# A change to a kernel

A Trainium2 kernel in raw Bass for eight cores. Each change is traced through the code before it is run; then its result is given, and at the end why.

## The inputs

From the reference program:

~~~python
kernel_name = 'mk_early_fusion_d1_tok_img256_7d6ab7'
~~~

The reference program's inputs, by name, type and shape, before any split over the cores:

~~~text
x: float32 [4, 256, 64, 64]
txt: float32 [4, 512, 256]
L0_tok_bases: float32 [256, 3]
L0_tok_W_spline: float32 [256, 768]
L0_tok_b_spline: float32 [256]
L0_tok_W_base: float32 [256, 256]
L0_tok_b_base: float32 [256]
L0_attn_t: float32 [4]
L0_attn_w_qkv: float32 [256, 384]
L0_attn_mem_kv: float32 [2, 4, 32, 4]
L0_attn_w_out: float32 [128, 256]
L0_attn_b_out: float32 [256]
L0_attn_g_out: float32 [256]
L0_attn_g_pre: float32 [256]
L0_ffn_W_ih: float32 [1024, 256]
L0_ffn_W_hh: float32 [1024, 256]
L0_ffn_b_ih: float32 [1024]
L0_ffn_b_hh: float32 [1024]
L0_ffn_W_lin: float32 [2, 256]
L0_ffn_b_lin: float32 [2]
L0_ffn_fw_att: float32 [1, 256]
L0_ffn_bw_att: float32 [1, 256]
~~~

## The kernel

This version passes the check below. Parts that the changes do not touch are left out, as marked.

~~~python
import concourse.bass as bass
from concourse import mybir
from contextlib import ExitStack
F32 = mybir.dt.float32
F16 = mybir.dt.float16
I32 = mybir.dt.int32
ALU = mybir.AluOpType
ACT = mybir.ActivationFunctionType
AX = mybir.AxisListType
CORES = 8
P = 128
E = 256
HALVES = E // P
HEADS, DH, MEM = 4, 32, 4
NB = 3
CH = 256
TPC = CH // P
LN_EPS = 1e-5
NORM_MIN = 1e-12
ROOT_E = float(E) ** 0.5
W_SCALE = 2.0 ** 9
H_SCALE = 2.0 ** 10
GATE_SCALE = W_SCALE * H_SCALE
SEGMENTS = 72
WARM = 56
GROUP = 3
COLS_X = SEGMENTS + 2
JOINT_TOL = 2.0 ** -17
GATES = (2, 0, 1, 3)
def reach(engine, semaphore, value):
    if value > 0:
        engine.wait_ge(semaphore, value)
G2 = 2
COLS = SEGMENTS * GROUP
X_PARTS = ((1, 0), (0, 0), (0, 1))
X_BLOCKS = [(half, pair, g) for half in range(HALVES) for pair in range(2) for g in range(G2)]
X_WORK = [(*b, kc, wp, xp) for b in X_BLOCKS for kc in range(HALVES) for wp, xp in X_PARTS]
def gate_view(bank):
    return bank[:, 0:G2 * COLS].rearrange("p (g t k) -> p g t k", g=G2, t=GROUP)
def x_product(pe, bank, wih, xr, work, l0, k0, segs, first):
    half, pair, g, kc, wp, xp = work
    return pe.matmul(gate_view(bank)[:, g, :, segs], wih[:, wp, kc, half * 4 + pair * 2 + g, :],
                     xr[:, xp, kc, l0:l0 + GROUP, k0 + segs.start:k0 + segs.stop],
                     start=(first and g == 0 and kc == 0 and (wp, xp) == X_PARTS[0]), stop=False, skip_group_check=True)
def token_phase(nc, keep, args):
    (x, txt, bases, w_spline, b_spline, w_base, b_base, w_qkv, mem_k, mem_v, w_out, b_out, g_out, g_pre,
     w_ih, w_hh, b_ih, b_hh) = args
    rows, xr_words, xr, hid, ident, ones = [keep[k] for k in ("rows", "xr_words", "xr", "hid", "ident", "ones")]
    wih, whh = keep["wih"], keep["whh"]
    T = x.shape[1] + txt.shape[0]
    CI, CT = x.shape[1] // CH, txt.shape[0] // CH
    C = CI + CT
    ORDER = [*range(CI, C), *range(CI)]
    WIDE = 4
    WC = WIDE * P
    N = T // WC
    AHEAD = 3
    assert N * WC == T
    EARLY = N - 2
    BLOCKS = [N - 1, *range(N - 1)]
    FIRST = EARLY * WC // CH
    COPIES = "ssvsvsvvv"
    assert CT * CH == WC and len(COPIES) == N
    with ExitStack() as ctx:
        def sb(name, shape, dt=F32):
            return ctx.enter_context(nc.sbuf_tensor(name, shape, dt))
        def sem(name):
            return ctx.enter_context(nc.semaphore(name))
        wsp = sb("wsp", [P, 2, NB, HALVES, E], F16)
        wba = sb("wba", [P, HALVES, E])
        wqkv = sb("wqkv", [P, 2, HALVES, 3 * P], F16)
# ... lines 72 to 89 left out
        ones16 = sb("ones16", [P, P], F16)
# ... lines 91 to 108 left out
        unT = sb("unT", [P, 2, HALVES * CH], F16)
# ... lines 110 to 123 left out
        wminus = [sb(f"wminus{i}", [P, WIDE]) for i in range(2)]
        wshift = [sb(f"wshift{i}", [P, WIDE]) for i in range(2)]
        wvar = sb("wvar", [P, WIDE])
        wrstd = [sb(f"wrstd{i}", [P, WIDE]) for i in range(2)]
        bank = keep["bank"]
        p_tok = bank[0:2]
        p_uT, p_k, p_q, p_v, p_qT, p_c = bank[2:8]
        p_eT = bank[0:2]
        p_mem = bank[2]
        p_y, p_yg = bank[0:2], bank[2:4]
        p_wT = [[bank[4], bank[5]], [bank[6], bank[7]]]
        squares = sb("squares", [P, WIDE, E])
        wun_both = sb("wun_both", [P, 2, WIDE, E])
# ... lines 137 to 143 left out
        v_all = xr_words[:, 0:T].rearrange("p (t d) -> p t d", d=P)
# ... lines 145 to 180 left out
        scale_ready = sem("scale_ready")
        un_ready = sem("un_ready")
        s_ready = sem("s_ready")
        uT_psum = sem("uT_psum")
        uT_ready = sem("uT_ready")
        k_psum = sem("k_psum")
        q_psum = sem("q_psum")
        v_psum = sem("v_psum")
        k_kept = sem("k_kept")
        v_kept = sem("v_kept")
        kstep = sem("kstep")
        qstep = sem("qstep")
        qs_ready = sem("qs_ready")
        q_exp = sem("q_exp")
        qn_ready = sem("qn_ready")
# ... lines 196 to 237 left out
        PARTS = ((1, 0), (0, 0), (0, 1))
        SPLINES = (NB - 1, *range(NB - 1))
        POOL_NB = NB - 1
        STEPS = 5
        SPLIT = 2 * HALVES * STEPS
        def chunk(c, width=CH):
            return slice(c * width, (c + 1) * width)
        def tiles(c, per=TPC):
            return slice(c * per, (c + 1) * per)
        LSEG = T // SEGMENTS
        KSEG = WC // LSEG
        assert KSEG * LSEG == WC
        def xr_cols(part, h, j):
            return xr[:, part, h, 0:LSEG, 1 + j * KSEG:1 + (j + 1) * KSEG]
        def by_segment(p_w):
            return p_w[:].rearrange("p (k l) -> p l k", l=LSEG)
        def slot(c):
            return 1 if c == C - 1 else 0
        def slots(c):
            return slice(slot(c) * TPC, (slot(c) + 1) * TPC)
        def copied(n):
            return (eT_act if COPIES[n] == "s" else eT_dve), COPIES[:n + 1].count(COPIES[n])
        def load_text(eng, c):
            eng.dma_start(rows[:, tiles(c), :], txt[chunk(c - CI), :].rearrange("(t p) d -> p t d", p=P))\
                .then_inc(txt_in[c - CI], 16)
        block = ctx.enter_context(nc.Block())
        @block.sync
        def _(sp):
            def load_x(k):
                reach(sp, silu_ready, k - 1)
                reach(sp, spline_ready, (k - 1) * NB)
                sp.dma_start(xc[k % 2][:], x[:, chunk(k)].rearrange("(h p) n -> p h n", p=P)).then_inc(x_in[k % 2], 16)
            sp.dma_start(hbase[:], bases).then_inc(hbase_in, 16)
            load_x(0)
            for j in SPLINES:
                sp.dma_start(wsp32[:, j], w_spline[:, j]).then_inc(wsp_in[j], 16)
            sp.dma_start(gpre[:], g_pre).then_inc(wqkv_in, 16)
            load_text(sp, CI)
            sp.dma_start(wba[:], w_base).then_inc(wba_in, 16)
            sp.dma_start(wqkv32, w_qkv).then_inc(wqkv_in, 16)
            for dst, src in ((bias_rows[0:1, 0, :], b_spline), (bias_rows[0:1, 1, :], b_base)):
                sp.dma_start(dst, src).then_inc(bias_rows_in, 16)
            load_x(1)
            load_text(sp, CI + 1)
            load_x(2)
            sp.dma_start(staged[:, 1], w_ih).then_inc(lstm_in, 16)
            sp.dma_start(wlast, w_ih[P - 1:P, HALVES - 1].rearrange("o m c -> o (m c)").broadcast_to([P, 8 * P]))\
                .then_inc(lstm_in, 16)
            sp.dma_start(hh_bias[:], b_hh).then_inc(lstm_in, 16)
            sp.wait_ge(wqkv_ready, HALVES)
            sp.dma_start(gate_bias, b_ih).then_inc(lstm_in, 16)
            load_x(3)
            sp.dma_start(staged[:, 0], w_hh).then_inc(whh_in, 16)
            for dst, src in ((wo, w_out), (mk, mem_k), (mv, mem_v), (bo, b_out.broadcast_to([P, E])),
                             (go, g_out.broadcast_to([P, E]))):
                sp.dma_start(dst[:], src).then_inc(weights_in, 16)
            for k in range(4, CI):
                load_x(k)
                if k == 7:
                    sp.wait_ge(bias_sum, 1)
                    sp.wait_ge(last_out, HALVES)
                    sp.dma_start(staged[P - 1:P, 1, HALVES - 1].rearrange("o m c -> o (m c)"), gate_bias)\
                        .then_inc(bias_in, 16)
        @block.gpsimd
        def _(pool):
# ... lines 303 to 307 left out
            pool.memset(w_row[:], W_SCALE).then_inc(consts, 1)
            pool.memset(ones16[:], 1.0).then_inc(consts, 1)
            pool.wait_ge(consts, 7)
            pool.affine_select(out=ident[:], in_=ident[:], compare_op=ALU.not_equal, fill=1.0, base=0,
# ... lines 312 to 316 left out
            def last_feature_out(k):
                pool.wait_ge(lstm_in, 4 * 16)
                w = staged[:, 1, k].rearrange("p m c -> p (m c)")
                pool.tensor_tensor(w, w, wlast, ALU.subtract).then_inc(last_out, 1)
# ... lines 321 to 338 left out
            def splines_low(k):
                reach(pool, tok_psum, k - 1)
                for n, j in enumerate(SPLINES):
                    if n > 0:
                        pool.wait_ge(spline_ready, k * NB + n + 1)
                        pool.tensor_tensor(spl_parts[k % 2][:, 1, j], spl[:, j], spl_parts[k % 2][:, 0, j], ALU.subtract)\
                            .then_inc(low_pool, 1)
# ... lines 346 to 348 left out
            def norm_powers(c):
                pool.wait_ge(roots_in, 2 * c + 2)
                pool.tensor_tensor(proot[slot(c)][:], vroot[slot(c)][:], expo[:], ALU.pow).then_inc(roots, 1)
            def residual_rows(c):
                pool.wait_ge(un_ready, c + 1)
                pool.wait_ge(scale_ready, 2 * c + 2)
                for t in range(TPC):
                    row = rows[:, ORDER[c] * TPC + t, :]
                    pool.tensor_scalar(row, row, sone[c % 2][:, t:t + 1], smean[c % 2][:, t:t + 1], ALU.mult, ALU.add)\
                        .then_inc(s_ready, 1)
# ... lines 359 to 405 left out
                    reach(pool, h1_ready, k - 1)
                    pool.tensor_tensor(rn[k % 2][:], sumsq[k % 3][:], root_expo[:], ALU.pow).then_inc(rn_ready, 1)
        @block.scalar
        def _(act):
            def rows_high(c):
                act.wait_ge(uT_psum, c + 1)
                reach(act, v_psum, c)
                act.activation(unT[:, 0], p_uT[:], ACT.Copy).then_inc(uhi_ready, 1)
            def splines(k, c):
                act.wait_ge(x_in[k % 2], 16 * (k // 2 + 1))
                reach(act, tok_psum, k - 1)
                reach(act, silu_ready, k)
                act.activation(slu[k % 2][:], xc[k % 2][:], ACT.Tanh, scale=0.5).then_inc(tanh_ready, 1)
                for n, j in enumerate(SPLINES):
                    reach(act, *((spl_low, k) if n == 0 else (low_pool, k * POOL_NB)))
                    for h in range(HALVES):
                        for dst in (spl[:, j, h, :], spl_parts[k % 2][:, 0, j, h, :]):
                            ins = act.activation(dst, xc[k % 2][:, h, :], ACT.Tanh, scale=hbase[:, h, j:j + 1])
                    ins.then_inc(spline_ready, 1)
                    if n == 0 and c >= 0:
                        rows_high(c)
# ... lines 427 to 430 left out
            act.wait_ge(wba_in, 16)
            act.activation(wba[:], wba[:], ACT.Copy, scale=0.5 * W_SCALE).then_inc(wba_ready, 1)
            act.wait_ge(gpre_ready, 1)
            act.wait_ge(wqkv_in, 2 * 16)
            for h in range(HALVES):
                act.activation(wqkv[:, 0, h, :], wqkv32[:, h, :], ACT.Copy, scale=gpre[:, h:h + 1]).then_inc(wqkv_step, 1)
            def keys(c):
                act.wait_ge(k_psum, c + 1)
                act.activation(kT_all[:, chunk(ORDER[c])], p_k[:, 0:CH], ACT.Copy, scale=1.0 / W_SCALE).then_inc(k_kept, 1)
            def values(c):
                act.wait_ge(v_psum, c + 1)
                act.activation(v_all[:, tiles(ORDER[c]), :].rearrange("p t d -> p (t d)"), p_v[:, 0:CH], ACT.Copy,
                               scale=1.0 / W_SCALE).then_inc(v_kept, 1)
            def queries_exp(c):
                act.wait_ge(qs_ready, c + 1)
                act.activation(qt[c % 2][:], qt[c % 2][:], ACT.Exp, scale=1.0 / W_SCALE).then_inc(q_exp, 1)
            def keys_exp(n):
                late = int(n >= EARLY)
                act.activation(kT_all[:, chunk(BLOCKS[n], WC)], kT_all[:, chunk(BLOCKS[n], WC)], ACT.Exp,
                               bias=kneg[:, late:late + 1], accum_out=zparts[:, n:n + 1]).then_inc(ek_ready, 1)
            def keys_copied(n):
                act.wait_ge(e_psum, n + 1)
                act.activation(ekT[n % 2].rearrange("p t d -> p (t d)"), p_eT[n % 2][:], ACT.Copy).then_inc(eT_act, 1)
            def queries_kept(c):
                act.wait_ge(qT_psum, c + 1)
                act.activation(qT_all[:, chunk(ORDER[c])], p_qT[:, 0:CH], ACT.Copy).then_inc(qT_ready, 1)
            for i in range(1, C - 1):
                if i >= 3:
# ... lines 459 to 498 left out
            act.wait_ge(weights_in, 16 * 5)
            act.activation(bo[:], bo[:], ACT.Copy, scale=1.0 / HEADS).then_inc(out_scaled, 1)
            act.activation(go[:], go[:], ACT.Copy, scale=ROOT_E).then_inc(out_scaled, 1)
            act.wait_ge(cT_psum, 1)
            act.activation(cT[:], p_c[:, 0:P], ACT.Copy).then_inc(cT_ready, 1)
            def rows_kept(j):
                act.wait_ge(wT_psum, j + 1)
                for h in range(1 if j == N - 2 else HALVES):
                    act.activation(xr_cols(0, h, j), by_segment(p_wT[j % 2][h]), ACT.Copy, scale=H_SCALE)\
                        .then_inc(xhi_ready, 1)
# ... lines 509 to 534 left out
        def _(pe):
# ... lines 536 to 554 left out
            def first_tokens():
                def product(t, j, h, wp, sp):
                    pe.matmul(p_tok[0][:, chunk(t, E)], spl_parts[0][:, sp, j, h, chunk(t, P)], wsp[:, wp, j, h, :],
                              start=(t == 0 and h == 0 and j == SPLINES[0] and (wp, sp) == PARTS[0]), stop=False,
                              skip_group_check=True)
# ... lines 560 to 572 left out
                for r in range(2):
                    mm = pe.matmul(p_c[:, 0:E], w_row[:], bias_rows[0:1, r, :], start=False, stop=(r == 1))
                mm.then_inc(bias_psum, 1)
                for n, j in enumerate(SPLINES):
                    pe.wait_ge(*((spl_low, 1) if n == 0 else (low_pool, n)))
# ... lines 578 to 588 left out
            def turned_queries(c):
                pe.wait_ge(qn_ready, c + 1)
                reach(pe, qT_ready, c)
                for t in range(TPC):
                    mm = pe.transpose(p_qT[:, chunk(t, P)], qt[c % 2][:, t, :], ident[:])
                mm.then_inc(qT_psum, 1)
            def turned_rows(c):
                pe.wait_ge(un_ready, c + 1)
                for h in range(HALVES):
                    for t in range(TPC):
                        mm = pe.transpose(p_uT[:, h * CH + t * P:h * CH + (t + 1) * P],
                                          un[c % 2][:, t, h * P:(h + 1) * P], ident[:])
                mm.then_inc(uT_psum, 1)
            def keys_queries_values(c):
                pe.wait_ge(uT_ready, c + 1)
                if c == 0:
                    pe.wait_ge(wqkv_ready, HALVES)
                reach(pe, k_kept, c)
                for h in range(HALVES):
                    for wp, up in PARTS:
                        mm = pe.matmul(p_k[:, 0:CH], wqkv[:, wp, h, P:2 * P], unT[:, up, chunk(h)],
                                       start=(h == 0 and (wp, up) == PARTS[0]), stop=(h == 1 and (wp, up) == PARTS[2]))
                mm.then_inc(k_psum, 1)
                for part, dst, taken, done in ((0, p_q, qs_ready, q_psum), (2, p_v, v_kept, v_psum)):
                    reach(pe, taken, c)
                    for t in range(TPC):
                        for h in range(HALVES):
                            for wp, up in PARTS:
                                mm = pe.matmul(dst[:, chunk(t, P)], unT[:, up, h * CH + t * P:h * CH + (t + 1) * P],
                                               wqkv[:, wp, h, part * P:(part + 1) * P],
                                               start=(h == 0 and (wp, up) == PARTS[0]),
                                               stop=(h == 1 and (wp, up) == PARTS[2]))
                    mm.then_inc(done, 1)
            def turned_keys(n):
                pe.wait_ge(ek_ready, n + 1)
                if n < 2:
                    pe.wait_ge(h_taken, CI - 1 + n)
                for t in range(WIDE):
                    mm = pe.transpose(p_eT[n % 2][:, chunk(t, P)], kT_all[:, BLOCKS[n] * WC + t * P:BLOCKS[n] * WC + (t + 1) * P],
                                      ident[:])
                mm.then_inc(e_psum, 1)
            def context(n):
                pe.wait_ge(*copied(n))
                late = n >= EARLY
                if n == EARLY:
                    pe.wait_ge(k_kept, C)
                pe.wait_ge(v_kept, C if late else FIRST)
                for t in range(WIDE):
                    mm = pe.matmul((p_k if late else p_c)[:, 0:P], ekT[n % 2][:, t, :], v_all[:, BLOCKS[n] * WIDE + t, :],
                                   start=(n in (0, EARLY) and t == 0), stop=(n in (EARLY - 1, N - 1) and t == WIDE - 1))
                return mm
            def spare(n, into=p_v):
                for _ in range(n):
                    pe.matmul(into[:], ones16[:], wsp[:, 0, 0].rearrange("p h e -> p (h e)"), start=True, stop=True)
            for _ in range(16):
                pe.matmul(p_v[:], ones16[:], ones16[:].unsqueeze(1).broadcast_to([P, 4, P]), start=True, stop=True)
            for i in range(C - 1):
                k = i - 1
                if k == 0:
                    first_tokens().then_inc(tok_psum, 1)
                elif 0 < k < CI:
                    reach(pe, h_taken, k - 1)
# ... lines 651 to 689 left out
            pe.wait_ge(cn_ready, 1)
            pe.transpose(p_c[:, 0:P], cnorm[:], ident[:]).then_inc(cT_psum, 1)
            spare(1)
            pe.wait_ge(cT_ready, 1)
            pe.matmul(p_c[:, P:P + E], cT[:], wo[:], start=True, stop=True).then_inc(cw_psum, 1)
            spare(2)
            pe.wait_ge(cw_ready, 1)
            def out_rows(j, mat, dst, taken, done):
                reach(pe, taken, j)
                pe.wait_ge(qT_ready, C if j == N - 2 else C - 1)
                for t in range(WIDE):
                    mm = pe.matmul(dst[t // 2][:, chunk(t % 2, E)], qT_all[:, j * WC + t * P:j * WC + (t + 1) * P],
                                   mat[:], start=True, stop=True)
                    if t % 2 == 1:
                        mm.then_inc(done, 1)
            out_rows(0, cw, p_y, sq_ready, y_psum)
            turned_queries(C - 1)
            pe.wait_ge(cwg_ready, 1)
            out_rows(0, cwg, p_yg, h1_ready, yg_psum)
            def projected(segs, first):
                pe.wait_ge(xlo_ready, (segs.stop - 1) // KSEG)
                for work in X_WORK:
                    half, pair = work[:2]
                    x_product(pe, bank[half * 2 + pair], wih, xr, work, LSEG - WARM, 0, segs, first)
            for j in range(1 - AHEAD, N + 1):
# ... lines 715 to 718 left out
                if j >= 1:
                    c = j - 1
                    reach(pe, xlo_ready, c - 1)
                    for t in range(WIDE):
                        pe.wait_ge(*((wun_ready, c * (WIDE - 1) + t + 1) if t < WIDE - 1 else (wun_pool, c + 1)))
                        for h in range(HALVES):
                            mm = pe.transpose(p_wT[c % 2][h][:, chunk(t, P)], wun[c % 2][:, t, h * P:(h + 1) * P],
                                              ident[:])
                    mm.then_inc(wT_psum, 1)
                    if c == N - 3:
                        pe.wait_ge(sq_ready, N)
# ... lines 730 to 737 left out
        def _(dve):
            G = TPC * HEADS
            dve.wait_ge(hbase_in, 16)
            dve.tensor_scalar(hbase[:], hbase[:], 0.5, None, ALU.mult).then_inc(hbase_ready, 1)
            def spline_weights(n):
                j = SPLINES[n]
                dve.wait_ge(wsp_in[j], 16)
                dve.tensor_scalar(wsp[:, 0, j], wsp32[:, j], 0.5 * W_SCALE, None, ALU.mult).then_inc(wsp_step, 1)
                dve.wait_ge(wsp_step, n + 1)
                dve.scalar_tensor_tensor(wsp[:, 1, j], wsp32[:, j], 0.5 * W_SCALE, wsp[:, 0, j], ALU.mult, ALU.subtract)\
                    .then_inc(wsp_ready, 1)
            def image_parts(k):
                dve.wait_ge(tanh_ready, k + 1)
                dve.scalar_tensor_tensor(slu[k % 2][:], slu[k % 2][:], 1.0, xc[k % 2][:], ALU.add, ALU.mult)\
                    .then_inc(silu_ready, 1)
                j = SPLINES[0]
                dve.wait_ge(spline_ready, k * NB + 1)
                dve.tensor_tensor(spl_parts[k % 2][:, 1, j], spl[:, j], spl_parts[k % 2][:, 0, j], ALU.subtract)\
                    .then_inc(spl_low, 1)
# ... lines 757 to 762 left out
            def take(k):
                if k == 0:
                    dve.wait_ge(bias_psum, 1)
                    dve.tensor_scalar(tok_bias[:], p_c[:, 0:E], 1.0 / W_SCALE, None, ALU.mult).then_inc(tok_bias_ready, 1)
                    dve.wait_ge(tok_bias_ready, 1)
                dve.wait_ge(tok_psum, k + 1)
                dve.scalar_tensor_tensor(rows[:, tiles(k), :], p_tok[k % 2][:].rearrange("p (t e) -> p t e", e=E),
                                         1.0 / W_SCALE, tok_bias[:].unsqueeze(1).broadcast_to([P, TPC, E]), ALU.mult,
                                         ALU.add).then_inc(h_taken, 1)
            def rows_low(c):
                dve.wait_ge(uhi_ready, c + 1)
                dve.tensor_tensor(unT[:, 1], p_uT[:], unT[:, 0], ALU.subtract).then_inc(uT_ready, 1)
            def queries(d, q3, qt3):
                dve.wait_ge(q_psum, d + 1)
                dve.tensor_reduce(qmax[:], q3, AX.X, ALU.max).then_inc(qstep, 1)
                dve.wait_ge(qstep, 3 * d + 1)
                reach(dve, qT_psum, d - 1)
                dve.tensor_tensor(qt3, q3, qmax[:].unsqueeze(2).broadcast_to([P, G, DH]), ALU.subtract)\
                    .then_inc(qs_ready, 1)
            def keys_max(d):
                dve.wait_ge(k_kept, d + 1)
                dve.tensor_reduce(kmx[:, d:d + 1], kT_all[:, chunk(ORDER[d])], AX.X, ALU.max).then_inc(kstep, 1)
            def row_stats(c):
                here = rows[:, tiles(ORDER[c]), :]
                if c < CT:
                    dve.wait_ge(txt_in[c], 16)
                else:
                    dve.wait_ge(h_taken, c - CT + 1)
                for t in range(TPC):
                    dve.bn_stats(stats[:, slot(c) * TPC + t, :], here[:, t, :]).then_inc(stat_a, 1)
                dve.wait_ge(stat_a, (c + 1) * TPC)
                for t in range(TPC):
                    dve.bn_aggr(mvar[:, slot(c) * TPC + t, :], stats[:, slot(c) * TPC + t, :]).then_inc(stat_b, 1)
                dve.wait_ge(stat_b, (c + 1) * TPC)
                root = vroot[slot(c)]
                dve.tensor_scalar(root[:, 0, :], mvar[:, slots(c), 1], LN_EPS, None, ALU.add).then_inc(roots_in, 1)
                dve.wait_ge(roots_in, 2 * c + 1)
                dve.scalar_tensor_tensor(root[:, 1, :], root[:, 0, :], (NORM_MIN / ROOT_E) ** 2, mvar[:, slots(c), 1],
                                         ALU.mult, ALU.max).then_inc(roots_in, 1)
            def normed_rows(c):
                here = rows[:, tiles(ORDER[c]), :]
                root = proot[slot(c)]
                dve.wait_ge(roots, c + 1)
                reach(dve, uT_psum, c - 1)
                for t in range(TPC):
                    ins = dve.tensor_scalar(un[c % 2][:, t, :], here[:, t, :], mvar[:, slot(c) * TPC + t, 0:1],
                                            root[:, 1, t:t + 1], ALU.subtract, ALU.mult)
                ins.then_inc(un_ready, 1)
                reach(dve, s_ready, (c - 1) * TPC)
                dve.tensor_scalar(sone[c % 2][:], root[:, 0, :], 1.0, None, ALU.add).then_inc(scale_ready, 1)
                dve.scalar_tensor_tensor(smean[c % 2][:], mvar[:, slots(c), 0], -1.0, root[:, 0, :], ALU.mult,
                                         ALU.mult).then_inc(scale_ready, 1)
            q3 = p_q[:, 0:CH].rearrange("p (g d) -> p g d", d=DH)
            def qt3(d):
                return qt[d % 2][:].rearrange("p t (g d) -> p (t g) d", d=DH)
            def queries_share(d):
                dve.wait_ge(q_exp, d + 1)
                dve.tensor_reduce(qsum[:], qt3(d), AX.X, ALU.add).then_inc(qstep, 1)
                dve.wait_ge(qstep, 3 * d + 2)
                dve.reciprocal(qsum[:], qsum[:]).then_inc(qstep, 1)
                dve.wait_ge(qstep, 3 * d + 3)
                dve.tensor_tensor(qt3(d), qt3(d), qsum[:].unsqueeze(2).broadcast_to([P, G, DH]), ALU.mult)\
                    .then_inc(qn_ready, 1)
            def keys_copied(n):
                dve.wait_ge(e_psum, n + 1)
                dve.tensor_copy(ekT[n % 2].rearrange("p t d -> p (t d)"), p_eT[n % 2][:]).then_inc(eT_dve, 1)
            for i in range(1, C - 1):
                c = i - 1
                row_stats(c)
                d = i - 2
                if d >= 0:
                    queries(d, q3, qt3(d))
                    keys_max(d)
                if d == FIRST:
                    dve.tensor_reduce(kmax[:, 0:1], kmx[:, 0:FIRST], AX.X, ALU.max).then_inc(kneg_early, 1)
                    dve.wait_ge(kneg_early, 1)
                    dve.tensor_scalar(kneg[:, 0:1], kmax[:, 0:1], -1.0, None, ALU.mult).then_inc(kneg_early, 1)
                normed_rows(c)
# ... lines 841 to 853 left out
                    take(i - CT)
                rows_low(c)
            row_stats(C - 2)
            take(CI - 1)
            row_stats(C - 1)
            normed_rows(C - 2)
            queries(C - 3, q3, qt3(C - 3))
            keys_max(C - 3)
            rows_low(C - 2)
            normed_rows(C - 1)
            queries_share(C - 3)
            keys_copied(2)
            queries(C - 2, q3, qt3(C - 2))
            rows_low(C - 1)
            keys_copied(4)
            keys_max(C - 2)
            queries_share(C - 2)
            keys_max(C - 1)
            dve.wait_ge(kstep, C + 1)
            dve.tensor_reduce(kmax[:, 1:2], kmx[:], AX.X, ALU.max).then_inc(kstep, 1)
            dve.wait_ge(kstep, C + 2)
            dve.tensor_scalar(kneg[:, 1:2], kmax[:, 1:2], -1.0, None, ALU.mult).then_inc(kstep, 1)
            queries(C - 1, q3, qt3(C - 1))
            keys_copied(6)
            dve.wait_ge(ek_ready, N)
            dve.wait_ge(mem_exp, 1)
            dve.tensor_reduce(zsum[:, 0:1], zparts[:, 0:EARLY], AX.X, ALU.add).then_inc(zstep, 1)
            dve.tensor_reduce(zsum[:, 1:2], zparts[:, EARLY:N + 1], AX.X, ALU.add).then_inc(zstep, 1)
            dve.wait_ge(zstep, 2)
# ... lines 883 to 891 left out
            dve.wait_ge(early_psum, 1)
            dve.tensor_scalar(csum[:], p_c[:, 0:P], fade[:, 0:1], None, ALU.mult).then_inc(csum_ready, 1)
            dve.wait_ge(c_psum, 1)
            dve.wait_ge(csum_ready, 1)
            dve.tensor_tensor(csum[:], csum[:], p_k[:, 0:P], ALU.add).then_inc(csum_ready, 1)
            dve.wait_ge(zstep, 4)
            dve.wait_ge(csum_ready, 2)
# ... lines 899 to 901 left out
            dve.wait_ge(cw_psum, 1)
            dve.tensor_tensor(cw[:], p_c[:, P:P + E], bo[:], ALU.add).then_inc(cw_ready, 1)
            dve.wait_ge(cw_ready, 1)
            dve.tensor_tensor(cwg[:], cw[:], go[:], ALU.mult).then_inc(cwg_ready, 1)
            queries_share(C - 1)
            def xhi(j):
                dve.wait_ge(wT_psum, j + 1)
                dve.tensor_scalar(xr_cols(0, 1, j), by_segment(p_wT[j % 2][1]), H_SCALE, None, ALU.mult).then_inc(xhi_dve, 1)
            def xlo(j, h):
                if j == N - 2 and h == 1:
                    dve.wait_ge(xhi_dve, 1)
                else:
                    dve.wait_ge(xhi_ready, j * HALVES + h + 1 - int(j == N - 1))
                return dve.scalar_tensor_tensor(xr_cols(1, h, j), by_segment(p_wT[j % 2][h]), H_SCALE, xr_cols(0, h, j), ALU.mult,
                                                ALU.subtract)
            for j in range(N):
# ... lines 918 to 928 left out
                for t in range(WIDE):
                    dve.bn_stats(stats[:, t, :], rows[:, j * WIDE + t, :]).then_inc(wstat_a, 1)
                if j >= 3 and j != N - 1:
                    xlo(j - 3, 1).then_inc(xlo_ready, 1)
# ... lines 933 to 944 left out
def scan_phase(nc, keep, w_lin, b_lin, fw, bw, out, T):
    xr, hid, ones, rows, ident = [keep[k] for k in ("xr", "hid", "ones", "rows", "ident")]
# ... lines 947 to 949 left out
    S, L = SEGMENTS, T // SEGMENTS
    EARLY_SEGS = keep["early_segs"]
    STEPS = WARM + L
    N_GROUPS = STEPS // GROUP
    assert S * L == T and STEPS % GROUP == 0 and G2 * COLS <= 512 and L % 2 == 0
    assert WARM <= L
    with ExitStack() as ctx:
        def sb(name, shape, dt=F32):
            return ctx.enter_context(nc.sbuf_tensor(name, shape, dt))
        def sem(name):
            return ctx.enter_context(nc.semaphore(name))
# ... lines 961 to 971 left out
        OUT = 512
        N = T // OUT
        TILES = OUT // P
        AHEAD = 3
# ... lines 976 to 981 left out
        TURNS = [0, 1, N - 1, *range(2, N - 1)]
        LATE_STORES = (N - 3, N - 1)
        def cols(n):
            return slice(n * OUT, (n + 1) * OUT)
        def done_rows(n):
            return inc[:, cols(n)].rearrange("p (t d) -> p t d", d=P)
        def out_rows(n):
            return out[cols(n), :].rearrange("(t p) d -> p t d", p=P)
        def res_rows(n):
            return rows[:, n * TILES:(n + 1) * TILES, 0:P]
# ... lines 992 to 996 left out
        def gates(s, half, pair):
            return gate_view(gp[s][half][pair])
        def hid_at(half, t):
            return hid[:, half, :].rearrange("p (k l) -> p k l", l=L)[:, :, t - WARM]
        def full_at(half, t):
            return hid_at(half, t) if t >= WARM else warm_h[:, half, :]
        def full_h(eng, h, dst, n):
            return eng.tensor_tensor(dst, fo[:, h, 1, 0:n, 1], tc[:, h, 0:n], ALU.mult)
        wlin = sb("wlin", [P, HALVES, 2])
# ... lines 1006 to 1056 left out
        PARTS = ((1, 0), (0, 0), (0, 1))
        HIGH, LOW = PARTS[:2], PARTS[2]
        block = ctx.enter_context(nc.Block())
        @block.gpsimd
        def _(pool):
            pool.memset(fo[:, :, 0, :, 0], 0.0).then_inc(zeroed, 1)
            pool.memset(cpair[:, :, 0, 1::2], 0.0).then_inc(zeroed, 1)
            def small():
                pool.wait_ge(small_in, 64)
                pool.tensor_tensor(wd1[:], wlin[:, :, 1], wlin[:, :, 0], ALU.subtract).then_inc(small_ready, 1)
                pool.tensor_tensor(margin[:], blin[:, 0:1], blin[:, 1:2], ALU.subtract).then_inc(small_ready, 1)
                pool.tensor_scalar(nfw[:], fwt[:], -1.0, None, ALU.mult).then_inc(small_ready, 1)
                pool.tensor_tensor(fmb[:], fwt[:], bwt[:], ALU.subtract).then_inc(small_ready, 1)
                pool.wait_ge(small_ready, 4)
                pool.tensor_copy(wdiff[:], wd1[:].unsqueeze(2).broadcast_to([P, HALVES, P])).then_inc(small_ready, 1)
            def wrapped(part):
                pool.tensor_copy(xr[:, part, :, L, 0:S], xr[:, part, :, 0, 1:S + 1]).then_inc(wrap_row, 1)
            for t in range(STEPS):
                for h in range(HALVES):
                    pool.wait_ge(tc_ready[h], t + 1)
                    reach(pool, h2_out[h], t)
                    full_h(pool, h, full_at(h, t), S).then_inc(h_out[h], 1)
                if t in (4, 6):
                    wrapped((t - 4) // 2)
                elif t == 8:
                    small()
            for n in range(N):
                if n < N - 1:
                    pool.wait_ge(twice_ready, n + 1)
                    pool.wait_ge(share_ready, n + 1)
                    pool.tensor_tensor(sums[:, cols(n)], sums[:, cols(n)], share[n % AHEAD][:], ALU.add)\
                        .then_inc(weighted, 1)
                if n >= 1:
                    m = n - 1
                    pool.wait_ge(weighted, m + 1)
                    pool.wait_ge(incs_ready, m + 1)
                    pool.tensor_tensor(sums[:, cols(m)], sums[:, cols(m)], incs[m % AHEAD][:], ALU.add)\
                        .then_inc(part_sum, 1)
        @block.sync
        def _(sp):
            for dst, src in ((wlin, w_lin), (blin, b_lin.broadcast_to([P, 2])), (fwt, fw), (bwt, bw)):
                sp.dma_start(dst[:], src).then_inc(small_in, 16)
            for m in range(N):
                if m not in LATE_STORES:
                    sp.wait_ge(rows_ready, m + 1)
                    sp.dma_start(out_rows(TURNS[m]), done_rows(TURNS[m])).then_inc(stored, 16)
            sp.wait_ge(stored, 16 * N)
        @block.scalar
        def _(act):
            def gate_gi(h, s, k, n):
                return act.activation(gi[:, h, :, 0:n], gates(s, h, 0)[:, :, k, 0:n], ACT.Tanh, scale=1.0 / GATE_SCALE)
            def gate_fo(h, s, k, n):
                return act.activation(fo[:, h, :, 0:n, 1], gates(s, h, 1)[:, :, k, 0:n], ACT.Sigmoid,
                                      scale=1.0 / GATE_SCALE)
            def tanh_c(h, new, n):
                return act.activation(tc[:, h, 0:n], cpair[:, h, new, 1:2 * n:2], ACT.Tanh, scale=0.5)
            for t in range(STEPS):
# ... lines 1114 to 1120 left out
                for h in range(HALVES):
                    act.wait_ge(c_new[h], t + 1)
                    tanh_c(h, (t + 1) % 2, S).then_inc(tc_ready[h], 1)
            act.activation(p_ones[:, 0:1], ones[:, 0:1], ACT.Copy).then_inc(ones_ready, 1)
            act.wait_ge(h_out[0], STEPS)
            act.wait_ge(small_ready, 5)
# ... lines 1127 to 1170 left out
        def _(pe):
            def x_matmul(grp, work):
                half, pair = work[:2]
                t0 = grp * GROUP
                l0, k0 = (t0 + L - WARM, 0) if t0 < WARM else (t0 - WARM, 1)
                segs = slice(EARLY_SEGS, S) if grp == 0 else slice(0, S)
                return x_product(pe, gp[grp % 2][half][pair], wih, xr, work, l0, k0, segs, grp > 0)
            PER_PAIR = len(X_WORK) // 4
            for n, work in enumerate(X_WORK):
                last = x_matmul(0, work)
                if n % PER_PAIR == PER_PAIR - 1:
                    half, pair = work[:2]
                    last.then_inc((gi_psum, fo_psum)[pair][half], 1)
            def spare(n, into=gp[1 - (N_GROUPS - 1) % 2][0][0]):
                for _ in range(n):
                    pe.matmul(into[:], wih[:, 0, 0, 0, :],
                              wih[:, 0, 1, 0:4, :].rearrange("p m c -> p (m c)"), start=True, stop=True)
            def next_group(t):
                grp, k = t // GROUP + 1, t % GROUP
                if grp < N_GROUPS:
                    if grp * GROUP < WARM < (grp + 1) * GROUP and k == 0:
                        pe.wait_ge(wrap_row, 2)
                    for work in X_WORK[len(X_WORK) * k // GROUP:len(X_WORK) * (k + 1) // GROUP]:
                        x_matmul(grp, work)
                else:
                    spare(3 if t < STEPS - 1 else 7)
            next_group(0)
            GI, FO = (0, 1), (2, 3)
            for t in range(1, STEPS):
                s, k, par = t // GROUP % 2, t % GROUP, t % 2
                def products(parts, kc, half, gates_of):
                    for part in parts:
                        for m in gates_of:
                            last = pe.matmul(gates(s, half, m // 2)[:, m % 2, k, :], whh[:, part[0], kc, half * 4 + m, :],
                                             hop[:, par, part[1], kc, :], start=False, stop=False, skip_group_check=True)
                    return last
# ... lines 1207 to 1221 left out
                products(PARTS, 0, 1, FO)
                products(PARTS, 1, 1, FO).then_inc(fo_psum[1], 1)
                next_group(t)
            def logits(n):
                for kc in range(HALVES):
                    mm = pe.matmul(p_logit[n % AHEAD][:], wdiff[:, kc, :], hid[:, kc, cols(n)], start=(kc == 0),
                                   stop=(kc == HALVES - 1))
                return mm
            def turned(n, m):
                for t in range(TILES):
                    mm = pe.transpose(p_part[m % 4][:, t * P:(t + 1) * P],
                                      sums[:, n * OUT + t * P:n * OUT + (t + 1) * P], ident[:])
                return mm
# ... lines 1235 to 1237 left out
            for n in range(N):
                reach(pe, w_ready, n - AHEAD + 1)
                logits(n).then_inc(logit_psum, 1)
                if n == 1:
                    pe.wait_ge(joint_step, 5)
                    pe.matmul(p_part[3][:, 0:1], ones[:], holds[:], start=True, stop=True).then_inc(joint_sum, 1)
            spare(18, p_part[0])
            for m, n in enumerate(TURNS):
# ... lines 1246 to 1282 left out
            def i_times_g(h, par, n):
                return dve.scalar_tensor_tensor(cpair[:, h, par, 2:2 * n + 2:2], gi[:, h, 1, 0:n], 1.0,
                                                gi[:, h, 0, 0:n], ALU.add, ALU.mult)
            def new_c(h, par, n):
                return dve.tensor_tensor_scan(cpair[:, h, 1 - par, 0:2 * n],
                                              fo[:, h, 0, 0:n, :].rearrange("p k two -> p (k two)"),
                                              cpair[:, h, par, 1:2 * n + 1], 0.0, ALU.mult, ALU.add)
            def high_h(h, new, n):
                return dve.scalar_tensor_tensor(hop[:, new, 0, h, 0:n], fo[:, h, 1, 0:n, 1], H_SCALE, tc[:, h, 0:n],
                                                ALU.mult, ALU.mult)
            def low_h(h, new, src, n):
                return dve.scalar_tensor_tensor(hop[:, new, 1, h, 0:n], src, H_SCALE, hop[:, new, 0, h, 0:n],
                                                ALU.mult, ALU.subtract)
# ... lines 1296 to 1332 left out
            def chosen(n):
                return dve.scalar_tensor_tensor(w[n % AHEAD][:], p_logit[n % AHEAD][:], margin[:, 0:1],
                                                hid[:, 0, cols(n)], ALU.is_gt, ALU.mult)
            def summed(n):
                start = inc[:, n * OUT - 1:n * OUT] if n else 0.0
                return dve.tensor_tensor_scan(inc[:, cols(n)], p_ones[:, 0:1].broadcast_to([P, OUT]),
                                              w[n % AHEAD][:], start, ALU.mult, ALU.add)
            def added(n, m):
                return dve.tensor_tensor(done_rows(n), p_part[m % 4][:].rearrange("p (t d) -> p t d", d=P), res_rows(n),
                                         ALU.add)
# ... lines 1343 to 1414 left out
def build(nc, x, txt, bases, w_spline, b_spline, w_base, b_base, w_qkv, mem_k, mem_v, w_out, b_out, g_out, g_pre,
          w_ih, w_hh, b_ih, b_hh, w_lin, b_lin, fw, bw, out):
    T = x.shape[1] + txt.shape[0]
    L = T // SEGMENTS
    with ExitStack() as ctx:
        def sb(name, shape, dt=F32):
            return ctx.enter_context(nc.sbuf_tensor(name, shape, dt))
        xr_words = sb("xr_words", [P, HALVES * (L + 1) * COLS_X])
        keep = {
            "rows": sb("rows", [P, T // P, E]),
# ... lines 1425 to 1427 left out
            "bank": [ctx.enter_context(nc.psum_tensor(f"bank{i}", [P, 512], F32)) for i in range(8)],
# ... lines 1429 to 1438 left out
        }
        token_phase(nc, keep, (x, txt, bases, w_spline, b_spline, w_base, b_base, w_qkv, mem_k, mem_v, w_out, b_out,
                               g_out, g_pre, w_ih, w_hh, b_ih, b_hh))
        scan_phase(nc, keep, w_lin, b_lin, fw, bw, out, T)
def layout(inputs):
    import numpy as np
    a = {k: np.asarray(v) for k, v in inputs.items()}
    B, C = a["x"].shape[0], a["x"].shape[1]
    def rows(w):
        return np.ascontiguousarray(w.reshape(HALVES, P, -1).transpose(1, 0, 2))
    def weights(order):
        def features(w, axis):
            halves = np.split(w, HALVES, axis=axis)
            return np.concatenate([halves[h] for h in order], axis=axis)
        def gate_tiles(w):
            v = w.reshape(4, HALVES, P, HALVES, P)[list(GATES)][:, order][:, :, :, order]
            return np.ascontiguousarray(v.transpose(4, 3, 1, 0, 2).reshape(P, HALVES, 8, P))
        def gate_row(b):
            return np.ascontiguousarray(b.reshape(4, HALVES, P)[list(GATES)][:, order].transpose(1, 0, 2)
                                        .reshape(1, 8 * P))
        def row(v):
            return np.ascontiguousarray(features(v.reshape(1, E), 1))
        def column(v):
            return np.ascontiguousarray(features(v.reshape(E), 0).reshape(HALVES, P).T)
        return {
            "bases": rows(a["L0_tok_bases"]),
            "w_spline": np.ascontiguousarray(features(a["L0_tok_W_spline"], 0).T.reshape(HALVES, P, NB, E)
                                             .transpose(1, 2, 0, 3)),
            "b_spline": row(a["L0_tok_b_spline"]),
            "w_base": rows(features(a["L0_tok_W_base"], 0).T),
            "b_base": row(a["L0_tok_b_base"]),
            "w_qkv": rows(features(a["L0_attn_w_qkv"], 0)),
            "mem_k": np.ascontiguousarray(a["L0_attn_mem_kv"][0].reshape(P, MEM)),
            "mem_v": np.ascontiguousarray(a["L0_attn_mem_kv"][1].reshape(P, MEM).T),
            "w_out": np.ascontiguousarray(features(a["L0_attn_w_out"], 1)),
            "b_out": row(a["L0_attn_b_out"]),
            "g_out": row(a["L0_attn_g_out"]),
            "g_pre": column(a["L0_attn_g_pre"]),
            "w_ih": gate_tiles(a["L0_ffn_W_ih"]),
            "w_hh": gate_tiles(a["L0_ffn_W_hh"]),
            "b_ih": gate_row(a["L0_ffn_b_ih"]),
            "b_hh": gate_row(a["L0_ffn_b_hh"]),
            "w_lin": rows(features(a["L0_ffn_W_lin"], 1).T),
            "b_lin": a["L0_ffn_b_lin"].reshape(1, 2),
            "fw": np.ascontiguousarray(column(a["L0_ffn_fw_att"])[:, 0:1]),
            "bw": np.ascontiguousarray(column(a["L0_ffn_bw_att"])[:, 0:1]),
        }
    orders = [[p, 1 - p] for p in range(HALVES)]
    shared = [weights(order) for order in orders]
    maps = []
    for core in range(CORES):
# ... lines 1490 to 1495 left out
def kernel(**inputs):
# ... lines 1497 to 1500 left out
    T = maps[0]["x"].shape[1] + maps[0]["txt"].shape[0]
    nc = bacc.Bacc("TRN2", target_bir_lowering=False, num_devices=CORES)
    args = [nc.dram_tensor(name, v.shape, mybir.dt.from_np(v.dtype), kind="ExternalInput").ap()
            for name, v in maps[0].items()]
    args.append(nc.dram_tensor("out", (T, P), F32, kind="ExternalOutput").ap())
# ... lines 1506 to 1510 left out
~~~

## The check

Each version is built for the chip and then run in the instruction-level simulator with its race detector on. The run must end, and the outputs must be finite and agree with the reference within bounds. A version can fail by a data race, a semaphore race, a deadlock, NaN or inf, wrong values, a read of memory that it has not written, or a refusal by the build. The simulator fills memory that was never written with NaN and refuses most reads of bytes that still belong to an earlier tile.

## Change 1, to the kernel above

~~~diff
--- before.py
+++ after.py
@@ -127,7 +127,7 @@
         wrstd = [sb(f"wrstd{i}", [P, WIDE]) for i in range(2)]
         bank = keep["bank"]
         p_tok = bank[0:2]
-        p_uT, p_k, p_q, p_v, p_qT, p_c = bank[2:8]
+        p_uT, p_k, *p_qv, p_qT, p_c = bank[2:8]
         p_eT = bank[0:2]
         p_mem = bank[2]
         p_y, p_yg = bank[0:2], bank[2:4]
@@ -184,8 +184,7 @@
         uT_psum = sem("uT_psum")
         uT_ready = sem("uT_ready")
         k_psum = sem("k_psum")
-        q_psum = sem("q_psum")
-        v_psum = sem("v_psum")
+        qv_psum = sem("qv_psum")
         k_kept = sem("k_kept")
         v_kept = sem("v_kept")
         kstep = sem("kstep")
@@ -409,7 +408,7 @@
         def _(act):
             def rows_high(c):
                 act.wait_ge(uT_psum, c + 1)
-                reach(act, v_psum, c)
+                reach(act, qv_psum, c)
                 act.activation(unT[:, 0], p_uT[:], ACT.Copy).then_inc(uhi_ready, 1)
             def splines(k, c):
                 act.wait_ge(x_in[k % 2], 16 * (k // 2 + 1))
@@ -438,8 +437,9 @@
                 act.wait_ge(k_psum, c + 1)
                 act.activation(kT_all[:, chunk(ORDER[c])], p_k[:, 0:CH], ACT.Copy, scale=1.0 / W_SCALE).then_inc(k_kept, 1)
             def values(c):
-                act.wait_ge(v_psum, c + 1)
-                act.activation(v_all[:, tiles(ORDER[c]), :].rearrange("p t d -> p (t d)"), p_v[:, 0:CH], ACT.Copy,
+                act.wait_ge(qs_ready, c + 1)
+                act.wait_ge(qv_psum, c + 1)
+                act.activation(v_all[:, tiles(ORDER[c]), :].rearrange("p t d -> p (t d)"), p_qv[c % 2][:, CH:2 * CH], ACT.Copy,
                                scale=1.0 / W_SCALE).then_inc(v_kept, 1)
             def queries_exp(c):
                 act.wait_ge(qs_ready, c + 1)
@@ -606,19 +606,20 @@
                 reach(pe, k_kept, c)
                 for h in range(HALVES):
                     for wp, up in PARTS:
-                        mm = pe.matmul(p_k[:, 0:CH], wqkv[:, wp, h, P:2 * P], unT[:, up, chunk(h)],
+                        mm = pe.matmul(p_k[:, 0:CH], wqkv[:, wp, h, 0:P], unT[:, up, chunk(h)],
                                        start=(h == 0 and (wp, up) == PARTS[0]), stop=(h == 1 and (wp, up) == PARTS[2]))
                 mm.then_inc(k_psum, 1)
-                for part, dst, taken, done in ((0, p_q, qs_ready, q_psum), (2, p_v, v_kept, v_psum)):
-                    reach(pe, taken, c)
-                    for t in range(TPC):
-                        for h in range(HALVES):
-                            for wp, up in PARTS:
-                                mm = pe.matmul(dst[:, chunk(t, P)], unT[:, up, h * CH + t * P:h * CH + (t + 1) * P],
-                                               wqkv[:, wp, h, part * P:(part + 1) * P],
-                                               start=(h == 0 and (wp, up) == PARTS[0]),
-                                               stop=(h == 1 and (wp, up) == PARTS[2]))
-                    mm.then_inc(done, 1)
+                reach(pe, qs_ready, c - 1)
+                reach(pe, v_kept, c - 1)
+                for t in range(TPC):
+                    both = p_qv[c % 2][:].rearrange("p (a t d) -> p t a d", a=2, t=TPC)[:, t]
+                    for h in range(HALVES):
+                        for wp, up in PARTS:
+                            mm = pe.matmul(both, unT[:, up, h * CH + t * P:h * CH + (t + 1) * P],
+                                           wqkv[:, wp, h, P:3 * P],
+                                           start=(t == 0 and h == 0 and (wp, up) == PARTS[0]),
+                                           stop=(t == TPC - 1 and h == 1 and (wp, up) == PARTS[2]), skip_group_check=True)
+                mm.then_inc(qv_psum, 1)
             def turned_keys(n):
                 pe.wait_ge(ek_ready, n + 1)
                 if n < 2:
@@ -637,11 +638,11 @@
                     mm = pe.matmul((p_k if late else p_c)[:, 0:P], ekT[n % 2][:, t, :], v_all[:, BLOCKS[n] * WIDE + t, :],
                                    start=(n in (0, EARLY) and t == 0), stop=(n in (EARLY - 1, N - 1) and t == WIDE - 1))
                 return mm
-            def spare(n, into=p_v):
+            def spare(n, into=p_qv[C % 2]):
                 for _ in range(n):
                     pe.matmul(into[:], ones16[:], wsp[:, 0, 0].rearrange("p h e -> p (h e)"), start=True, stop=True)
             for _ in range(16):
-                pe.matmul(p_v[:], ones16[:], ones16[:].unsqueeze(1).broadcast_to([P, 4, P]), start=True, stop=True)
+                pe.matmul(p_qv[0][:], ones16[:], ones16[:].unsqueeze(1).broadcast_to([P, 4, P]), start=True, stop=True)
             for i in range(C - 1):
                 k = i - 1
                 if k == 0:
@@ -773,7 +774,7 @@
                 dve.wait_ge(uhi_ready, c + 1)
                 dve.tensor_tensor(unT[:, 1], p_uT[:], unT[:, 0], ALU.subtract).then_inc(uT_ready, 1)
             def queries(d, q3, qt3):
-                dve.wait_ge(q_psum, d + 1)
+                dve.wait_ge(qv_psum, d + 1)
                 dve.tensor_reduce(qmax[:], q3, AX.X, ALU.max).then_inc(qstep, 1)
                 dve.wait_ge(qstep, 3 * d + 1)
                 reach(dve, qT_psum, d - 1)
@@ -812,7 +813,8 @@
                 dve.tensor_scalar(sone[c % 2][:], root[:, 0, :], 1.0, None, ALU.add).then_inc(scale_ready, 1)
                 dve.scalar_tensor_tensor(smean[c % 2][:], mvar[:, slots(c), 0], -1.0, root[:, 0, :], ALU.mult,
                                          ALU.mult).then_inc(scale_ready, 1)
-            q3 = p_q[:, 0:CH].rearrange("p (g d) -> p g d", d=DH)
+            def q3(d):
+                return p_qv[d % 2][:, 0:CH].rearrange("p (g d) -> p g d", d=DH)
             def qt3(d):
                 return qt[d % 2][:].rearrange("p t (g d) -> p (t g) d", d=DH)
             def queries_share(d):
@@ -831,7 +833,7 @@
                 row_stats(c)
                 d = i - 2
                 if d >= 0:
-                    queries(d, q3, qt3(d))
+                    queries(d, q3(d), qt3(d))
                     keys_max(d)
                 if d == FIRST:
                     dve.tensor_reduce(kmax[:, 0:1], kmx[:, 0:FIRST], AX.X, ALU.max).then_inc(kneg_early, 1)
@@ -857,13 +859,13 @@
             take(CI - 1)
             row_stats(C - 1)
             normed_rows(C - 2)
-            queries(C - 3, q3, qt3(C - 3))
+            queries(C - 3, q3(C - 3), qt3(C - 3))
             keys_max(C - 3)
             rows_low(C - 2)
             normed_rows(C - 1)
             queries_share(C - 3)
             keys_copied(2)
-            queries(C - 2, q3, qt3(C - 2))
+            queries(C - 2, q3(C - 2), qt3(C - 2))
             rows_low(C - 1)
             keys_copied(4)
             keys_max(C - 2)
@@ -873,7 +875,7 @@
             dve.tensor_reduce(kmax[:, 1:2], kmx[:], AX.X, ALU.max).then_inc(kstep, 1)
             dve.wait_ge(kstep, C + 2)
             dve.tensor_scalar(kneg[:, 1:2], kmax[:, 1:2], -1.0, None, ALU.mult).then_inc(kstep, 1)
-            queries(C - 1, q3, qt3(C - 1))
+            queries(C - 1, q3(C - 1), qt3(C - 1))
             keys_copied(6)
             dve.wait_ge(ek_ready, N)
             dve.wait_ge(mem_exp, 1)
@@ -1446,6 +1448,9 @@
     B, C = a["x"].shape[0], a["x"].shape[1]
     def rows(w):
         return np.ascontiguousarray(w.reshape(HALVES, P, -1).transpose(1, 0, 2))
+    def key_first(w):
+        q, k, v = np.split(w, 3, axis=1)
+        return np.concatenate([k, q, v], axis=1)
     def weights(order):
         def features(w, axis):
             halves = np.split(w, HALVES, axis=axis)
@@ -1467,7 +1472,7 @@
             "b_spline": row(a["L0_tok_b_spline"]),
             "w_base": rows(features(a["L0_tok_W_base"], 0).T),
             "b_base": row(a["L0_tok_b_base"]),
-            "w_qkv": rows(features(a["L0_attn_w_qkv"], 0)),
+            "w_qkv": rows(key_first(features(a["L0_attn_w_qkv"], 0))),
             "mem_k": np.ascontiguousarray(a["L0_attn_mem_kv"][0].reshape(P, MEM)),
             "mem_v": np.ascontiguousarray(a["L0_attn_mem_kv"][1].reshape(P, MEM).T),
             "w_out": np.ascontiguousarray(features(a["L0_attn_w_out"], 1)),
~~~

### Trace

1. Hunks in order.
- Unpack of `bank[2:8]`: the names `p_q`, `p_v` become the list `p_qv`.
- Semaphores `q_psum`, `v_psum` become `qv_psum`.
- `rows_high` waits on `qv_psum`.
- `values` adds a wait on `qs_ready`, and reads columns 256:512 of `p_qv[c % 2]`.
- `keys_queries_values`: keys use weight columns 0:128. One product of 256 columns gives queries and values, with one `start`, one `stop`, and waits at `c - 1`.
- `spare` default and the 16 warm-up matmuls use `p_qv`.
- `queries` waits on `qv_psum`; `q3` becomes a function of the chunk, at four calls.
- `layout` reorders `w_qkv` to keys, queries, values.

2. Constants. `COPIES` has 9 letters, so N = 9 and T = 9·512 = 4608. `CT * CH == WC` gives CT = 2, hence CI = 16 and C = 18. EARLY = 7 and FIRST = 7·512/256 = 14.

3. Unpacking. `bank[2:8]` holds six banks: `p_uT` is 2, `p_k` 3, `p_qv` [4, 5], `p_qT` 6, `p_c` 7. The neighbours keep their banks. The printed uses of the old names are all replaced.

4. Are weights and columns matched? `np.split(w, 3, axis=1)` cuts the 384 columns into q, k, v, and the result is k, q, v. `0:P` is therefore k and `P:3 * P` is q then v. The old code took k at `P:2 * P`, q at part 0 and v at part 2. The high half in ACT covers the whole width of `wqkv32[:, h, :]`. The low-half code is left out. No printed line singles out a column range of `wqkv` elsewhere.

5. Output pattern. `"p (a t d) -> p t a d"` with a = 2, t = 2 gives d = 128. For t = 0 the output is columns 0:128 and 256:384; for t = 1 it is 128:256 and 384:512. The moving operand gives q in its first 128 columns and v in its last 128. So q fills 0:256 with tile t at t·128, which is what `q3(d)` reads, and v fills 256:512, which is what `values` reads. The output has 256 elements, inside one 2 KiB bank, and the partition dim stays dim 0. A differing shape of moving operand and output already occurs in the warm-up product (4×128 into 512).

6. Does the single `start` cover t = 1? The Trainium skill's PSUM page says `first_mm` clears the written-bits over the whole bank in the written quadrants, and a matmul without it overwrites where the bit is clear. The matmul at t = 0, h = 0, part (1, 0) is issued first, clears the bank, and sets only columns 0:128 and 256:384. The first t = 1 product meets clear bits and overwrites; its other five add. For chunk 2 in bank 4 the old bits of chunk 0 are cleared again. A second `start` at t = 1 is not needed, and matmuls complete in order. `skip_group_check=True` removes the group check for the t = 1 product without start.

7. Can PE write a bank still being read? c = 0 and c = 1 need no wait from `reach`, since banks 4 and 5 have no earlier reader. c = 2 waits for `qs_ready` 1 and `v_kept` 1, so chunk 0 has been read out. c = 9 waits for 8 and 8: chunk 7 is done, in bank 5. c = 17 waits for 16 and 16: chunk 15 is done. The counts are exact.

8. Do DVE and ACT now collide on one bank? The PSUM page says two readers of one bank and quadrant collide even on disjoint columns. For chunk c, DVE reads in `tensor_reduce` and then in the `tensor_tensor` that increments `qs_ready`; the first is awaited through `qstep`. `values(c)` waits for `qs_ready` at c + 1 and so begins after both. While DVE reads chunk c + 1, it is in the other bank. DVE reading chunk c + 2 needs `qv_psum` c + 3, whose PE writes required `v_kept` c + 1. The added wait closes this.

9. `rows_high(c)` overwrites `unT[:, 0]` after `qv_psum` c, the last product of chunk c − 1, which issues after the key products. `rows_low(c)` follows through `uhi_ready`. Both reuses are ordered.

10. `spare` now writes `p_qv[18 % 2]`, bank 4. The last chunk, 17, is in bank 5, and chunk 16 is in bank 4. Is chunk 16 read out? At the printed `spare(1)` and `spare(2)` after `cT`, `context` at n = 7 and 8 has waited for `v_kept` 18, and `values` itself waited for `qs_ready`, so every q and v has been read. The earlier calls fall in left-out lines; in the old kernel each had to be ordered after the last `values` read of bank 5, and that same event now implies both readers are finished. The warm-up writes bank 4 before chunk 0 on the same engine.

11. Later owners. `p_wT[0]` takes banks 4 and 5. The first row transposes follow `turned_queries(C - 1)`, which waited for `qn_ready` 18, after `queries(17)`; `v_kept` 18 was awaited too. Bank 5, now read by DVE for chunk 17, is covered.

12. Does the new wait in `values` close a cycle? `values(c)` needs DVE's `queries(c)`, which needs `qv_psum` c + 1 and `qT_psum` c − 1. The latter leads through `queries_share(c - 2)` to ACT's `queries_exp(c - 2)`, two chunks back. In the tail, `queries(16)` comes after `keys_copied(2)` and `queries_share(15)`, so ACT must have issued `keys_exp(2)` and `queries_exp(15)` before `values(16)`. `queries(17)` comes after `keys_copied(4)`, `queries_share(16)` and `keys_max(17)`, so ACT must issue `keys_exp(4)`, `queries_exp(16)` and `keys(17)` before `values(17)`. ACT's calls are in left-out lines and their order cannot be checked. No printed line contradicts that order.

13. PE side of the same question. `context` before n = 7 asks only `v_kept` 14, reached by `values(13)` and `queries(13)`, before the tail. The late contexts ask 18, but DVE needs no late context before `queries(17)`; `kneg[:, 1:2]` is issued before it. `keys_copied(6)` stands after it, and `values(17)` does not need that copy. No cycle appears in printed lines.

14. Weighing. Layout, written-bits, bank reuse and reader exclusion all close with exact counts. The riskiest new access is ACT's read of columns 256:512 in the bank DVE also reads, closed by `act.wait_ge(qs_ready, c + 1)`. That wait is also the residual risk: a hang in the tail, if ACT's unprinted order places `values` before an exponential DVE needs. The forecast is a pass, with deadlock second.

Verdict before the run: it passes the check (chance of passing: 72 in 100).

### Result

The version passed the check.

## Why change 1 passed

A near version failed with a data race:

~~~text
PsumBankConflict: PSUM bank conflict (core 0): Activation READ(bank4) and the earlier DVE READ(bank4) both use PSUM bank 4, partitions 0-31, and nothing orders them: the earlier instruction is DVE instruction #32 and engine Activation is only synchronized with DVE instructions through #25.
Prior Instruction I-3057 : DVE TensorReduce wait:S[qv_psum]>=1 out=[dt.float32@qmax_set:[[8, 128], [1, 8]]] in=[dt.float32@bank4_set:[[512, 128], [32, 8], [1, 32]]] op=AluOpType.max axis=AxisListType.X  update:S[qstep]++1
[cut]
~~~

From that version to this one:

~~~diff
--- before.py
+++ after.py
@@ -438,4 +438,5 @@
                 act.activation(kT_all[:, chunk(ORDER[c])], p_k[:, 0:CH], ACT.Copy, scale=1.0 / W_SCALE).then_inc(k_kept, 1)
             def values(c):
+                act.wait_ge(qs_ready, c + 1)
                 act.wait_ge(qv_psum, c + 1)
                 act.activation(v_all[:, tiles(ORDER[c]), :].rearrange("p t d -> p (t d)"), p_qv[c % 2][:, CH:2 * CH], ACT.Copy,
~~~

The change puts queries and values of one chunk in one bank. In the kernel before it, DVE read bank 4 (`p_q`) and ACT read bank 5 (`p_v`), so the two readers could overlap. Now `q3(d)` reads columns 0:256 and `values` reads columns 256:512 of the same `p_qv[c % 2]`, and the one count `qv_psum` announces both results, so alone it would release both engines together.

The PSUM page of the Trainium skill gives the deciding rule: two engines on one bank and quadrant at the same time collide, two reads on disjoint columns included. The line that keeps them apart is `act.wait_ge(qs_ready, c + 1)`. That count comes from the `tensor_tensor` that is the second DVE read of the bank, and it waits on `qstep` for the first, so both reads are finished. For the next chunk DVE is in the other bank. Its return to this one needs `qv_psum` c + 3, behind `reach(pe, v_kept, c - 1)`.

The near version differs in that line alone. Its message names an ACT read and the DVE `TensorReduce` on bank 4, waiting for `qv_psum` of 1: chunk 0's maximum, DVE #32, while ACT was ordered only through #25. The ACT instruction is cut, but the one added line stands in `values` and removes the report, so the read is one of `values`. It is `values(0)`: a later `values` on bank 4 waits for `qv_psum` of at least 3, and PE gives that count only after `reach(pe, qs_ready, c - 1)` has seen chunk 0's reads finished. The rule and the message agree.

On a chip. No chip run of this version is shown, and a pass in the simulator leaves that open.

The trace in hindsight. The forecast was right. Step 8 decided it: it found the two readers of one bank and closed them with the same wait that the near version lacks. Step 10 rested partly on a guess: "each had to be ordered after the last `values` read" concerns left-out `spare` calls, which could also stand between chunks. Steps 4 and 12 named left-out lines too: the low half of `wqkv` and ACT's call order. The pass settles the tail doubt of steps 12 to 14: ACT's order does not close a cycle with the new wait. It also shows that in the simulator the `spare` calls meet no unordered reader and the reordered weights give values within bounds.

To carry over. When results read by two engines are merged into one PSUM bank and quadrant, check that a semaphore orders the last read of one engine before the first read of the other, even when both only read and their columns are disjoint.
